# A change to a kernel

A Trainium2 kernel in raw Bass. Each change is traced through the code before it is run; then its result is given, and at the end why.

## The inputs

From the reference program:

~~~python
kernel_name = 'mk_early_fusion_d1_tok_img1024_r4_230333'
~~~

The reference program's inputs, by name, type and shape:

~~~text
x: float32 [64, 3, 96, 96]
txt: float32 [64, 32, 256]
L0_tok_W_lin: float32 [256, 768]
L0_tok_b_lin: float32 [256]
L0_tok_class_token: float32 [1, 1, 256]
L0_tok_position_embeddings: float32 [1, 37, 256]
L0_attn_W_dq: float32 [256, 64]
L0_attn_W_uq: float32 [64, 256]
L0_attn_q_ln_g: float32 [64]
L0_attn_q_ln_b: float32 [64]
L0_attn_W_dkv: float32 [256, 64]
L0_attn_W_ukv: float32 [64, 512]
L0_attn_kv_ln_g: float32 [64]
L0_attn_kv_ln_b: float32 [64]
L0_attn_W_o: float32 [256, 256]
L0_ffn_w12: float32 [8, 1024, 256]
L0_ffn_w3: float32 [8, 256, 512]
L0_ffn_gate_w: float32 [8, 256]
~~~

## The kernel

This version passes the check below. Parts that the changes do not touch are left out, as marked.

~~~python
import concourse.bass as bass
from concourse import mybir
from contextlib import ExitStack
P = 128
BATCH, IMG, TXT = 64, 36, 32
S = 1 + IMG + TXT
TOKENS = BATCH * S
TOKEN_TILES = -(-TOKENS // P)
PADDED = TOKEN_TILES * P
D = 256
F = 768
FK = F // P
DK = D // P
IMG_TOKENS = BATCH * IMG
PER_TILE = P // IMG
EMB = PER_TILE * IMG
IMG_TILES = -(-BATCH // PER_TILE)
HEADS, DH = 16, 16
PAIR = 2 * S
PAIRS = HEADS // 2
ROWS = 8
SLOTS = -(-S // ROWS)
KEYS = [3 * ROWS, 6 * ROWS, S]
OFFSETS = [3 * sum(KEYS[:k]) for k in range(3)]
WIDTH = 3 * sum(KEYS)
REACH = S + SLOTS * ROWS
PROJ = D // 4
E = 8
TOP = 2
HID = 512
HK = HID // P
TILES = (TOKENS * TOP - E) // P + E
# ... lines 33 to 36 left out
def build(nc, patches, txt, w_lin, b_lin, cls, pos, w_down, gamma, beta, w_uq, w_uk, w_uv, w_o, w12, w3, gate, out):
# ... lines 38 to 42 left out
    h_rows = nc.dram_tensor("h_rows", [PADDED, D], fp32, kind="Internal").ap()
    normed_rows = nc.dram_tensor("normed_rows", [PADDED, D], fp32, kind="Internal").ap()
    ctx = ExitStack()
    with ctx:
        def sem(name):
            return ctx.enter_context(nc.semaphore(name))
        def sb(stack, name, shape, dt=fp32):
            return stack.enter_context(nc.sbuf_tensor(name, shape, dt))
        def ps(stack, name, shape, dt=fp32):
            return stack.enter_context(nc.psum_tensor(name, shape, dt))
# ... lines 53 to 55 left out
        ident = sb(ctx, "ident", [P, P])
        consts_ready = sem("consts_ready")
        pads_cleared = sem("pads_cleared")
        until_gate(nc, sb, ps, sem, locals())
        route_and_experts(nc, ctx, sb, ps, sem, locals())
def until_gate(nc, sb, ps, sem, env):
    with ExitStack() as ctx:
# ... lines 63 to 70 stand in the diff
        zero_rows = sb(ctx, "zero_rows", [P, D])
        c_t = sb(ctx, "c_t", [P, PADDED])
        rows = sb(ctx, "rows", [P, TOKEN_TILES, D])
        o_t = sb(ctx, "o_t", [P, DK, PADDED])
        v_sb = [sb(ctx, f"v_sb{n}", [S, HEADS // 2, 4, DH]) for n in range(4)]
        p_t = [sb(ctx, f"p_t{n}", [S, SLOTS * P]) for n in range(2)]
        env = {**env, **locals()}
        embed(nc, sb, ps, sem, env)
        compress(nc, sb, ps, sem, env)
        attention(nc, sb, ps, sem, env)
        output(nc, sb, ps, sem, env)
def after(eng, semaphore, value):
    if not (isinstance(value, int) and value <= 0):
        eng.wait_ge(semaphore, value)
# ... lines 85 to 100 left out
def embed(nc, sb, ps, sem, env):
    ALU, ACT = env["ALU"], env["ACT"]
    patches, txt, h_rows, ident = (env[n] for n in ("patches", "txt", "h_rows", "ident"))
    w_down_sb, gamma_sb, beta_sb, absorbed, w_v, w_o_sb, gate_sb, minus_half, o_t, v_sb, p_t = (
        env[n] for n in ("w_down_sb", "gamma_sb", "beta_sb", "absorbed", "w_v", "w_o_sb",
                         "gate_sb", "minus_half", "o_t", "v_sb", "p_t"))
    consts_ready, zero_rows = env["consts_ready"], env["zero_rows"]
    by_batch = h_rows[0:TOKENS, :].rearrange("(b s) d -> b s d", s=S)
    with ExitStack() as ctx:
# ... lines 110 to 114 left out
        cls_sb = sb(ctx, "cls_sb", [BATCH, D])
        cls_pos_sb = sb(ctx, "cls_pos_sb", [BATCH, D])
        ps_emb = [ps(ctx, f"ps_emb{n}", [P, 512])[0:EMB, 0:D] for n in range(2)]
        patch_in = [sem(f"patch_in{n}") for n in range(3)]
        w_lin_in, small_in, base_in = sem("w_lin_in"), sem("small_in"), sem("base_in")
        emb_mm, emb_added = sem("emb_mm"), sem("emb_added")
# ... lines 121 to 130 stand in the diff
            return min(PER_TILE, BATCH - t * PER_TILE)
        @block.sync
        def _(sp):
            sp.dma_start(w_lin_sb[:, :, :], env["w_lin"].rearrange("(k p) d -> p k d", p=P)).then_inc(w_lin_in, 16)
            for t in range(IMG_TILES):
                n = batches(t) * IMG
                if t >= 3:
                    sp.wait_ge(emb_mm, t - 2)
                at = t * FK * EMB
                sp.dma_start(patch_sb[t % 3][:, 0:FK * n], patches[:, at:at + FK * n]).then_inc(patch_in[t % 3], 16)
                if t == 1:
                    sp.dma_start(w_down_sb[:, :, :],
# ... lines 143 to 150 stand in the diff
                                 env["gate"].rearrange("(k p) e -> p k e", p=P)).then_inc(small_in, 16)
# ... lines 152 to 158 stand in the diff
            pool.memset(ident[:, :], 0.0).then_inc(consts_ready, 1)
            pool.wait_ge(consts_ready, 3)
            pool.affine_select(out=ident[:, :], in_=ident[:, :], compare_op=ALU.not_equal, fill=1.0, base=0,
                               pattern=[[-1, P]], channel_multiplier=1).then_inc(consts_ready, 1)
            for n in range(4):
# ... lines 164 to 172 stand in the diff
        def _(act):
            act.dma_start(wq_heads[:, :, :], env["w_uq"]).then_inc(heads_in, 16)
            act.dma_start(wk_heads[:, :, :], env["w_uk"]).then_inc(heads_in, 16)
            act.dma_start(base_sb[:, :], env["b_lin"].to_broadcast([EMB, D])).then_inc(base_in, 16)
            for n in range(PER_TILE):
                act.dma_start(img_pos_sb[n * IMG:(n + 1) * IMG, :], env["pos"][1:1 + IMG, :]).then_inc(base_in, 16)
# ... lines 179 to 188 stand in the diff
                act.wait_ge(emb_added, t + 1)
                for n in range(batches(t)):
# ... lines 191 to 193 left out
            for n in range(2):
                act.wait_ge(emb_stored[n], 16 * sum(batches(t) for t in range(n, IMG_TILES, 2)))
# ... lines 196 to 207 left out
                                  ALU.add).then_inc(emb_added, 1)
        @block.tensor
# ... lines 210 to 219 stand in the diff
                pe.wait_ge(patch_in[t % 3], 16 * (t // 3 + 1))
                if t >= 2:
                    pe.wait_ge(emb_added, t - 1)
                for k in range(FK):
                    mm = pe.matmul(ps_emb[t % 2][0:n, :], patch_sb[t % 3][:, k * n:(k + 1) * n], w_lin_sb[:, k, :],
                                   start=(k == 0), stop=(k == FK - 1))
                mm.then_inc(emb_mm, 1)
def compress(nc, sb, ps, sem, env):
    ALU, ACT = env["ALU"], env["ACT"]
    h_rows, rows, ident, minus_half, w_down_sb, gamma_sb, beta_sb, c_t = (
        env[n] for n in ("h_rows", "rows", "ident", "minus_half", "w_down_sb", "gamma_sb", "beta_sb", "c_t"))
    with ExitStack() as ctx:
# ... lines 232 to 250 left out
        N = TOKEN_TILES
        HEAD, ALL = 7, N + 4
# ... lines 253 to 259 left out
        def _(sp):
            def body(s, quarter, active):
                par = quarter % 2
                if active(0):
                    if not isinstance(s, int) or s >= 2:
                        sp.wait_ge(loaded[par], parity_count(1, s - 2, par))
                    src = h_rows[s * P:(s + 1) * P, :] if isinstance(s, int) else h_rows[bass.ds(s * P, P), :]
                    sp.dma_start(row_of(rows, s), src).then_inc(loaded[par], 16)
# ... lines 268 to 297 left out
        def _(pe):
            def body(s, quarter, active):
                par = quarter % 2
                if active(2):
                    pe.wait_ge(xt_copied, s - 1)
                    after(pe, cn_ready, s - 5)
                    for k in range(DK):
                        mm = pe.matmul(ps_down[(quarter - 2) % 4], xn_t[par][:, k, :], w_down_sb[:, k, :], start=(k == 0),
                                       stop=(k == DK - 1))
                    mm.then_inc(down_done, 1)
                if active(4):
                    pe.wait_ge(cn_ready, s - 3)
                    after(pe, ct_copied, s - 5)
                    pe.transpose(ps_ct[par], cn[par][:, :], ident[:, :]).then_inc(ct_done, 1)
                if active(1):
                    pe.wait_ge(xn_ready, s)
                    after(pe, xt_copied, s - 2)
                    for k in range(DK):
                        mm = pe.transpose(ps_xt[1 - par][:, k, :], xn[1 - par][:, k * P:(k + 1) * P], ident[:, :])
                    mm.then_inc(xt_done, 1)
            run(pe, body)
        @block.vector
        def _(dve):
            def body(s, quarter, active):
# ... lines 322 to 326 left out
                if active(1):
                    dve.wait_ge(rstd1_done, s)
                    after(dve, xt_done, s - 2)
                    dve.tensor_scalar(xn[1 - par][:, :], row_of(rows, s - 1), mv1[1 - par][:, 0:1],
                                      rstd1[1 - par][:, 0:1], ALU.subtract, ALU.mult).then_inc(xn_ready, 1)
# ... lines 332 to 360 left out
def attention(nc, sb, ps, sem, env):
    ALU, ACT, AX = env["ALU"], env["ACT"], env["AX"]
    absorbed, w_v, c_t, o_t, v_sb, p_t, ident = (
# ... lines 364 to 370 stand in the diff
        lane_i = sb(ctx, "lane_i", [P, 2], env["i32"])
        lane = sb(ctx, "lane", [P, 3])
        masked = sb(ctx, "masked", [P, WIDTH])
        probs = [sb(ctx, f"probs{n}", [P, WIDTH]) for n in range(4)]
        row_max = sb(ctx, "row_max", [P, SLOTS])
        row_sum = sb(ctx, "row_sum", [P, SLOTS])
        inv_sum = [sb(ctx, f"inv_sum{n}", [P, SLOTS]) for n in range(2)]
# ... lines 378 to 385 stand in the diff
        v_done, v_copied = sem("v_done"), sem("v_copied")
        scores_done = sem("scores_done")
        zero_marked, masked_done, max_done, shifted, exp_done = (
            sem("zero_marked"), sem("masked_done"), sem("max_done"), sem("shifted"), sem("exp_done"))
# ... lines 390 to 396 stand in the diff
                body(s, s % 4, lambda k: 0 <= s - k < BATCH)
        def by_slot(tile, k):
            return tile[:, OFFSETS[k]:OFFSETS[k] + 3 * KEYS[k]].rearrange("p (j c) -> p j c", j=3)
        @block.sync
        def _(sp):
            out, zero_rows, pads_cleared = (env[n] for n in ("out", "zero_rows", "pads_cleared"))
            W3, early_in = env["W3"], sem("early_in")
# ... lines 404 to 411 stand in the diff
                                 env["w3"][e].rearrange("(c p) d -> p c d", p=P)).then_inc(early_in, 16)
                    sp.dma_start(env["W12"][0][:, e * 2 * HID:(e + 1) * 2 * HID],
                                 env["w12"][e, 0:P, :]).then_inc(early_in, 16)
            sp.wait_ge(early_in, 16 * E * 2)
            sp.dma_start(out[PADDED:OUT_ROWS, :], zero_rows[0:OUT_ROWS - PADDED, 0:D]).then_inc(pads_cleared, 16)
            sp.wait_ge(pads_cleared, 16)
        @block.gpsimd
        def _(pool):
# ... lines 420 to 423 left out
            def body(s, quarter, active):
                par = quarter % 2
                if active(3):
# ... lines 427 to 430 left out
                    for k in range(3):
                        last = pool.tensor_tensor(
                            by_slot(x, k), by_slot(x, k),
                            inv_sum[1 - par][:, 3 * k:3 * k + 3].unsqueeze(2).to_broadcast([P, 3, KEYS[k]]), ALU.mult)
                    last.then_inc(probs_ready, 1)
            run(pool, body)
        @block.scalar
        def _(act):
# ... lines 439 to 446 stand in the diff
                    for a in range(2):
                        last = act.activation(
                            g_sb[quarter // 2][:, a, :, h:h + 2, :].rearrange("p j h q -> p h j q"),
# ... lines 450 to 486 stand in the diff
            def body(s, quarter, active):
# ... lines 488 to 558 stand in the diff
        def _(dve):
            dve.wait_ge(ranks_made, 4)
# ... lines 561 to 570 left out
            def body(s, quarter, active):
                par = quarter % 2
                if active(2):
                    b, x = s - 2, probs[(quarter - 2) % 4]
                    dve.wait_ge(scores_done, b + 1)
                    dve.scalar_tensor_tensor(masked[:, :], ps_s[par][:, 0:WIDTH], 0.0, blocked[:, :], ALU.is_equal,
                                             ALU.max).then_inc(zero_marked, 1)
                if active(3):
                    b3, x3 = s - 3, probs[(quarter - 3) % 4]
                    dve.wait_ge(exp_done, b3 + 1)
                    for k in range(3):
                        last = dve.tensor_reduce(row_sum[:, 3 * k:3 * k + 3], by_slot(x3, k), AX.X, ALU.add)
# ... lines 583 to 589 stand in the diff
                    dve.wait_ge(sum_done, b3 + 1)
                    after(dve, probs_ready, s - 4)
# ... lines 592 to 604 left out
def output(nc, sb, ps, sem, env):
    ALU, ACT = env["ALU"], env["ACT"]
    normed_rows = env["normed_rows"]
    out, rows, scores_all, ident, minus_half, w_o_sb, gate_sb, o_t = (
        env[n] for n in ("out", "rows", "scores_all", "ident", "minus_half", "w_o_sb", "gate_sb", "o_t"))
    with ExitStack() as ctx:
# ... lines 611 to 628 left out
        N = TOKEN_TILES
        HEAD, ALL = 7, N + 4
# ... lines 631 to 637 left out
        def _(sp):
            def body(s, par, active):
                if active(1):
                    sp.wait_ge(h_out_ready, s)
                    b = s - 1
                    dst = out[b * P:(b + 1) * P, :] if isinstance(b, int) else out[bass.ds(b * P, P), :]
                    sp.dma_start(dst, h_out[1 - par][:, :]).then_inc(h_stored[1 - par], 16)
                if active(2):
                    sp.wait_ge(xn2_ready, s - 1)
                    b = s - 2
                    dst = normed_rows[b * P:(b + 1) * P, :] if isinstance(b, int) else normed_rows[bass.ds(b * P, P), :]
                    sp.dma_start(dst, xn2[par][:, :]).then_inc(xn2_stored[par], 16)
# ... lines 650 to 662 left out
        def _(act):
            def body(s, par, active):
                if active(0):
                    after(act, wo_done, s - 1)
                    src = o_t[:, :, s * P:(s + 1) * P] if isinstance(s, int) else o_t[:, :, bass.ds(s * P, P)]
                    act.activation(o_tile[par][:, :, :], src, ACT.Copy).then_inc(o_ready, 1)
                if active(3):
                    act.wait_ge(x2t_done, s - 2)
                    after(act, gate_done, s - 4)
                    act.activation(xn2_t[1 - par][:, :, :], ps_x2t[1 - par], ACT.Copy).then_inc(x2t_copied, 1)
            run(act, body)
        @block.tensor
        def _(pe):
            def body(s, par, active):
                if active(0):
                    pe.wait_ge(o_ready, s + 1)
                    after(pe, h_out_ready, s - 1)
                    for k in range(DK):
                        mm = pe.matmul(ps_wo[par], o_tile[par][:, k, :], w_o_sb[:, k, :], start=(k == 0),
                                       stop=(k == DK - 1))
                    mm.then_inc(wo_done, 1)
                if active(2):
                    pe.wait_ge(xn2_ready, s - 1)
                    after(pe, x2t_copied, s - 3)
                    for k in range(DK):
                        mm = pe.transpose(ps_x2t[par][:, k, :], xn2[par][:, k * P:(k + 1) * P], ident[:, :])
                    mm.then_inc(x2t_done, 1)
                if active(3):
                    pe.wait_ge(x2t_copied, s - 2)
                    after(pe, gate_copied, s - 4)
                    for k in range(DK):
                        mm = pe.matmul(ps_gate[1 - par], xn2_t[1 - par][:, k, :], gate_sb[:, k, :], start=(k == 0),
                                       stop=(k == DK - 1))
                    mm.then_inc(gate_done, 1)
            run(pe, body)
        @block.vector
        def _(dve):
            def body(s, par, active):
# ... lines 701 to 706 left out
                if active(2):
# ... lines 708 to 710 left out
                    dve.tensor_scalar(xn2[par][:, :], h_out[par][:, :], mv2[par][:, 0:1], rstd2[par][:, 0:1], ALU.subtract,
                                      ALU.mult).then_inc(xn2_ready, 1)
# ... lines 713 to 716 left out
                if active(4):
                    b = s - 4
                    dve.wait_ge(gate_done, b + 1)
                    dst = (scores_all[:, b, :] if isinstance(b, int)
                           else scores_all[:, bass.ds(b, 1), :].rearrange("p a e -> p (a e)"))
                    dve.tensor_copy(dst, ps_gate[par]).then_inc(gate_copied, 1)
# ... lines 723 to 727 left out
def route_and_experts(nc, outer, sb, ps, sem, env):
# ... lines 729 to 734 stand in the diff
        tie_rank = sb(ctx, "tie_rank", [P, E])
        before = sb(ctx, "before", [P, P])
        ones = sb(ctx, "ones", [P, P])
        iota_i = sb(ctx, "iota_i", [P, P], i32)
        token_i = sb(ctx, "token_i", [P, NT], i32)
        first = [sb(ctx, f"first{n}", [P, NT, E]) for n in range(TOP)]
        work = sb(ctx, "work", [P, NT, E])
# ... lines 742 to 745 left out
        both = sb(ctx, "both", [P, NT, E])
# ... lines 747 to 751 left out
        slot_f = sb(ctx, "slot_f", [P, TOP, NT])
        slot_i = sb(ctx, "slot_i", [P, TOP, NT], i32)
        tile_no = sb(ctx, "tile_no", [P, TILES])
        token_f = sb(ctx, "token_f", [P, NT])
        prob = sb(ctx, "prob", [P, TOP, NT])
        slot_tile_i = sb(ctx, "slot_tile_i", [P, TOP, NT], i32)
        slot_tile = sb(ctx, "slot_tile", [P, TOP, NT])
# ... lines 759 to 766 stand in the diff
        target_i = sb(ctx, "target_i", [P, TILES], i32)
        tile_expert = sb(ctx, "tile_expert", [1, TILES])
        tile_expert_i = sb(ctx, "tile_expert_i", [1, TILES], i32)
# ... lines 770 to 772 left out
        x_t = [sb(ctx, f"x_t{n}", [P, DK, P]) for n in range(2)]
# ... lines 774 to 784 left out
        ps_owner = ps_h[1][:, 0, 0:2 * TILES]
# ... lines 786 to 795 left out
        w_staged, gate_done = sem("w_staged"), sem("moe_gate_done")
# ... lines 797 to 810 stand in the diff
        block = ctx.enter_context(nc.Block())
        @block.gpsimd
        def _(pool):
            pool.iota(token_i[:, :], pattern=[[P, NT]], base=1, channel_multiplier=1).then_inc(made, 1)
            pool.iota(iota_i[:, 0:E], pattern=[[-1, E]], base=E, channel_multiplier=0).then_inc(made, 1)
            pool.iota(iota_i[:, E:E + TILES], pattern=[[1, TILES]], base=0, channel_multiplier=0).then_inc(made, 1)
# ... lines 817 to 819 left out
            pool.wait_ge(made, 6)
# ... lines 821 to 831 stand in the diff
                pool.indirect_dma_start(
                    out=x_in[par][:, :], out_offset=None, in_=normed_rows[:, :],
                    in_offset=bass.IndirectOffsetOnAxis(ap=source[par][:, 0:1], axis=0),
# ... lines 835 to 838 left out
            def body(s, par, active):
                if active(-AHEAD):
                    known = s + AHEAD + 1 if isinstance(s, int) else pool.to_reg(s + AHEAD + 1)
                    turned = s + 1 if isinstance(s, int) else pool.to_reg(s + 1)
                    pool.wait_ge(slots_ready, 1)
                    pool.wait_ge(source_known, known)
                    pool.wait_ge(xt_done, turned)
# ... lines 846 to 861 left out
            pool.wait_ge(y_added, 16 * TILES)
        @block.vector
        def _(dve):
# ... lines 865 to 878 left out
            scores = scores_all
            for n in range(TOP):
# ... lines 881 to 885 left out
                if n == 0:
                    link(dve.scalar_tensor_tensor(rest[:, :, :], first[0][:, :, :], MASKED, scores_all[:, :, :],
                                                  ALU.mult, ALU.add))
                    scores = rest
            link(dve.tensor_tensor(both[:, :, :], first[0][:, :, :], first[1][:, :, :], ALU.add))
            dve.memset(both[TOKENS - (NT - 1) * P:P, NT - 1, :], 0.0).then_inc(both_ready, 1)
# ... lines 892 to 912 left out
            for n in range(TOP):
                link(dve.tensor_tensor(work[:, :, :], work2[:, :, :], first[n][:, :, :], ALU.mult))
# ... lines 915 to 918 left out
            link(dve.tensor_copy(slot_tile[:, :, :], slot_tile_i[:, :, :]))
# ... lines 920 to 940 stand in the diff
            link(dve.tensor_scalar(pad_row[:, :], owner[:, :], 0.0, trash_row[:, 0:1], ALU.is_equal, ALU.mult))
# ... lines 942 to 944 left out
            def column(table, t):
                return table[:, t:t + 1] if isinstance(t, int) else table[:, bass.ds(t, 1)]
            for n in range(AHEAD):
                dve.tensor_copy(source[n][:, :], column(source_i, n)).then_inc(source_known, 1)
            def body(s, par, active):
# ... lines 950 to 952 left out
                if active(1):
# ... lines 954 to 957 left out
                    dve.tensor_tensor(hidden_t[1 - par][:, :, :].rearrange("p c t -> p (c t)"), gated[:, :],
                                      ps_h[1 - par][:, 1, :], ALU.mult).then_inc(hidden_ready, 1)
                if active(2):
# ... lines 961 to 967 left out
                    dve.tensor_scalar(y_sb[par][:, :], ps_y[par][:, 0:D], weight[par][:, 0:1], None,
                                      ALU.mult).then_inc(y_ready, 1)
            peeled = run_steps(dve, body, HEAD, END, TILES)
            for s in range(END, ALL):
                peeled(s, TILES)
        @block.scalar
        def _(act):
            for k in range(1, DK):
                for e in range(E):
                    act.dma_start(W12[k][:, e * 2 * HID:(e + 1) * 2 * HID],
# ... lines 978 to 983 stand in the diff
                    after(act, h_done, s - 1)
                    act.activation(x_t[par][:, :, :], ps_xt[:, :, :], ACT.Copy).then_inc(xt_copied, 1)
                if active(0):
                    expert = expert_of(act, s)
                    after(act, h_done, s - 1)
                    for k in range(DK):
                        last = act.activation(w_tile[par][:, k, :], W12[k][:, bass.ds(expert * (2 * HID), 2 * HID)], ACT.Copy)
# ... lines 991 to 998 left out
            for s in range(END, ALL):
                peeled(s, TILES)
        @block.tensor
        def _(pe):
            pe.wait_ge(both_ready, 1)
            pe.wait_ge(made, 7)
# ... lines 1005 to 1018 stand in the diff
                if active(2):
                    down_expert = expert_of(pe, s - 2)
                if active(0):
                    pe.wait_ge(x_loaded[par], 16 * (s // 2 + 1) if isinstance(s, int) else (s - par + 2) * 8)
                    after(pe, xt_copied, s)
                    for k in range(DK):
                        mm = pe.transpose(ps_xt[:, k, :], x_in[par][:, k * P:(k + 1) * P], ident[:, :])
                    mm.then_inc(xt_done, 1)
                if active(1):
# ... lines 1028 to 1031 left out
                    for half in range(2):
                        for c in range(HK):
                            for k in range(DK):
                                mm = pe.matmul(ps_h[1 - par][:, half, c * P:(c + 1) * P],
                                               w_tile[1 - par][:, k, half * HID + c * P:half * HID + (c + 1) * P],
                                               x_t[1 - par][:, k, :], start=(k == 0), stop=(k == DK - 1))
                        mm.then_inc(h_done if half else gate_done, 1)
                if active(2):
# ... lines 1040 to 1042 left out
                    for c in range(HK):
                        mm = pe.matmul(ps_y[par][:, 0:D], hidden_t[par][:, c, :],
                                       W3[:, bass.ds(down_expert * (HK * D) + c * D, D)],
                                       start=(c == 0), stop=(c == HK - 1))
                    mm.then_inc(y_done, 1)
# ... lines 1048 to 1089 left out
~~~

## The check

Each version is built for the chip and then run in the instruction-level simulator with its race detector on. The run must end, and the outputs must be finite and agree with the reference within bounds. A version can fail by a data race, a semaphore race, a deadlock, NaN or inf, wrong values, a read of memory that it has not written, or a refusal by the build. The simulator fills memory that was never written with NaN and refuses most reads of bytes that still belong to an earlier tile.

## Change 1, to the kernel above

~~~diff
--- before.py
+++ after.py
@@ -63,8 +63,8 @@
         w_down_sb = sb(ctx, "w_down_sb", [P, DK, P])
         gamma_sb = sb(ctx, "gamma_sb", [P, 1])
         beta_sb = sb(ctx, "beta_sb", [P, 1])
-        absorbed = sb(ctx, "absorbed", [P, PAIRS, P])
-        w_v = sb(ctx, "w_v", [P, D])
+        absorbed = sb(ctx, "absorbed", [P, PAIRS // 2, P])
+        w_v = sb(ctx, "w_v", [P, P])
         w_o_sb = sb(ctx, "w_o_sb", [P, DK, D])
         gate_sb = sb(ctx, "gate_sb", [P, DK, E])
         minus_half = sb(ctx, "minus_half", [P, 2])
@@ -121,10 +121,10 @@
         emb_stored = [sem(f"emb_stored{n}") for n in range(2)]
         base_ready, rows_laid, zeros_made = sem("base_ready"), sem("rows_laid"), sem("zeros_made")
         rows_padded = sem("rows_padded")
-        SMALL = 6
+        SMALL = 7
         wq_heads = sb(ctx, "wq_heads", [DH, HEADS, PROJ])
         wk_heads = sb(ctx, "wk_heads", [DH, HEADS, PROJ])
-        ps_absorbed = [ps(ctx, f"ps_absorbed{n}", [P, 512])[0:PROJ, :] for n in range(2)]
+        ps_absorbed = ps(ctx, "ps_absorbed", [P, 512])
         heads_in, absorbed_done, absorbed_copied = sem("heads_in"), sem("absorbed_done"), sem("absorbed_copied")
         block = ctx.enter_context(nc.Block())
         def batches(t):
@@ -143,8 +143,9 @@
                                  env["w_down"].rearrange("(k p) d -> p k d", p=P)).then_inc(small_in, 16)
                     sp.dma_start(gamma_sb[:, :], env["gamma"]).then_inc(small_in, 16)
                     sp.dma_start(beta_sb[:, :], env["beta"]).then_inc(small_in, 16)
-                    sp.wait_ge(zeros_made, 1)
-                    sp.dma_start(w_v[PROJ:P, :], env["w_uv"]).then_inc(small_in, 16)
+                    for k in range(2):
+                        sp.dma_start(w_v[k * PROJ:(k + 1) * PROJ, :],
+                                     env["w_uv"][:, k * P:(k + 1) * P]).then_inc(small_in, 16)
                     sp.dma_start(w_o_sb[:, :, :],
                                  env["w_o"].rearrange("(k p) d -> p k d", p=P)).then_inc(small_in, 16)
                     sp.dma_start(gate_sb[:, :, :],
@@ -152,7 +153,6 @@
             sp.wait_ge(small_in, 16 * SMALL)
         @block.gpsimd
         def _(pool):
-            pool.memset(w_v[0:PROJ, :], 0.0).then_inc(zeros_made, 1)
             pool.memset(zero_rows[:, :], 0.0).then_inc(zeros_made, 1)
             pool.memset(minus_half[:, :], -0.5).then_inc(consts_ready, 1)
             pool.memset(o_t[:, :, TOKENS:PADDED], 0.0).then_inc(consts_ready, 1)
@@ -164,9 +164,7 @@
                 pool.memset(v_sb[n][:, :, :, :], 0.0).then_inc(consts_ready, 1)
             for n in range(2):
                 pool.memset(p_t[n][:, :], 0.0).then_inc(consts_ready, 1)
-            pool.wait_ge(consts_ready, 10)
-            pool.memset(absorbed[PROJ:P, :, :], 0.0).then_inc(consts_ready, 1)
-            pool.wait_ge(zeros_made, 2)
+            pool.wait_ge(zeros_made, 1)
             pool.dma_start(h_rows[TOKENS:PADDED, :], zero_rows[0:PADDED - TOKENS, 0:D]).then_inc(rows_padded, 16)
             pool.wait_ge(rows_padded, 16)
         @block.scalar
@@ -179,10 +177,9 @@
             act.dma_start(cls_sb[:, :], env["cls"].to_broadcast([BATCH, D])).then_inc(base_in, 16)
             act.dma_start(cls_pos_sb[:, :], env["pos"][0:1, :].to_broadcast([BATCH, D])).then_inc(base_in, 16)
             act.dma_start(by_batch[:, 1 + IMG:S, :], txt.rearrange("(b t) d -> b t d", t=TXT)).then_inc(rows_laid, 16)
-            for n in range(2):
-                act.wait_ge(absorbed_done, n + 1)
-                act.activation(absorbed[0:PROJ, n * (PAIRS // 2):(n + 1) * (PAIRS // 2), :],
-                               ps_absorbed[n].rearrange("p (h d) -> p h d", d=P), ACT.Copy).then_inc(absorbed_copied, 1)
+            act.wait_ge(absorbed_done, 1)
+            act.activation(absorbed[:, :, :].rearrange("p h d -> p (h d)"), ps_absorbed[:, :],
+                           ACT.Copy).then_inc(absorbed_copied, 1)
             act.wait_ge(base_ready, 2)
             act.dma_start(by_batch[:, 0, :], cls_sb[:, :]).then_inc(rows_laid, 16)
             for t in range(IMG_TILES):
@@ -210,10 +207,11 @@
         def _(pe):
             pe.wait_ge(heads_in, 32)
             for h in range(HEADS):
-                mm = pe.matmul(ps_absorbed[h // PAIRS][:, (h % PAIRS) * PROJ:(h % PAIRS + 1) * PROJ], wq_heads[:, h, :],
-                               wk_heads[:, h, :], start=True, stop=True)
-                if h % PAIRS == PAIRS - 1:
-                    mm.then_inc(absorbed_done, 1)
+                pair, o = h // 2, h % 2
+                part = slice(pair // 2 % 2 * PROJ, (pair // 2 % 2 + 1) * PROJ)
+                at = (pair // 4 * 2 + pair % 2) * P + o * PROJ
+                mm = pe.matmul(ps_absorbed[part, at:at + PROJ], wq_heads[:, h, :], wk_heads[:, h, :], start=True, stop=True)
+            mm.then_inc(absorbed_done, 1)
             pe.wait_ge(w_lin_in, 16)
             for t in range(IMG_TILES):
                 n = batches(t) * IMG
@@ -364,7 +362,8 @@
         env[n] for n in ("absorbed", "w_v", "c_t", "o_t", "v_sb", "p_t", "ident"))
     with ExitStack() as ctx:
         CHUNK = 4
-        kv_low = sb(ctx, "kv_low", [PROJ, 4 * CHUNK * S])
+        SPAN = CHUNK * S + REACH - PAIR
+        c_swap = sb(ctx, "c_swap", [P, 4, SPAN])
         g_sb = [sb(ctx, f"g_sb{n}", [P, 2, SLOTS, PAIRS, ROWS]) for n in range(2)]
         blocked = sb(ctx, "blocked", [P, WIDTH])
         key_rank = sb(ctx, "key_rank", [P, WIDTH], env["i32"])
@@ -378,8 +377,9 @@
         ps_s = [ps(ctx, f"ps_s{n}", [P, 512]) for n in range(2)]
         ps_g = [ps(ctx, f"ps_g{n}", [P, 512])[:, 0:2 * REACH].rearrange("p (h t) -> p h t", h=2) for n in range(2)]
         ps_pt = [ps(ctx, f"ps_pt{n}", [P, 512]) for n in range(2)]
-        ps_v = ps(ctx, "ps_v", [P, 512])[0:S, 0:D]
-        ps_o = ps(ctx, "ps_o", [P, 512])[:, 0:DK * SLOTS * ROWS].rearrange("p (u q) -> p u q", u=DK)
+        ps_vo = ps(ctx, "ps_vo", [P, 2, 512])
+        ps_v = ps_vo[0:S, :, 0:P]
+        ps_o = ps_vo[:, 1, D:D + DK * SLOTS * ROWS].rearrange("p (u q) -> p u q", u=DK)
         keys_in = [sem(f"keys_in{n}") for n in range(4)]
         ranks_made, lanes_made, blocked_made = sem("ranks_made"), sem("lanes_made"), sem("blocked_made")
         g_done, g_copied = sem("g_done"), sem("g_copied")
@@ -390,7 +390,7 @@
         sum_done, inv_done, probs_ready = sem("sum_done"), sem("inv_done"), sem("probs_ready")
         pt_done, pt_copied = sem("pt_done"), sem("pt_copied")
         o_done, o_copied = sem("o_done"), sem("o_copied")
-        ALL = BATCH + 5
+        ALL = BATCH + 6
         block = ctx.enter_context(nc.Block())
         def run(eng, body):
             for s in range(ALL):
@@ -404,8 +404,9 @@
             for c in range(BATCH // CHUNK):
                 if c >= 4:
                     sp.wait_ge(scores_done, (c - 3) * CHUNK)
-                at = c % 4 * CHUNK * S
-                sp.dma_start(kv_low[:, at:at + CHUNK * S], c_t[PROJ:P, c * CHUNK * S:(c + 1) * CHUNK * S]).then_inc(keys_in[c % 4], 16)
+                for k in range(2):
+                    sp.dma_start(c_swap[k * PROJ:(k + 1) * PROJ, c % 4, :],
+                                 c_t[(1 - k) * PROJ:(2 - k) * PROJ, c * CHUNK * S:c * CHUNK * S + SPAN]).then_inc(keys_in[c % 4], 16)
                 if 3 <= c < 3 + E:
                     e = c - 3
                     sp.dma_start(W3[:, e * HK * D:(e + 1) * HK * D].rearrange("p (c d) -> p c d", c=HK),
@@ -439,8 +440,7 @@
             def body(s, quarter, active):
                 par = quarter % 2
                 def copy_projected(k):
-                    n = 2 * s + k
-                    act.wait_ge(g_done, n + 1)
+                    act.wait_ge(g_done, s + 1)
                     if k == 0 and par == 0:
                         after(act, scores_done, s - 2)
                     h = 4 * par + 2 * k
@@ -450,37 +450,35 @@
                             ps_g[k][:, :, a * S:a * S + SLOTS * ROWS].rearrange("p h (j q) -> p h j q", q=ROWS), ACT.Copy)
                     last.then_inc(g_copied, 1)
                 def copy_turned(k):
-                    n = (s - 4) * 3 + k
-                    act.wait_ge(pt_done, n + 1)
+                    b = s - 5
+                    act.wait_ge(pt_done, 3 * b + k + 1)
                     if k == 0:
-                        after(act, o_done, s - 5)
-                    bank = (par + k) % 2
-                    act.activation(p_t[par][0:KEYS[k], 3 * k * P:(3 * k + 3) * P], ps_pt[bank][0:KEYS[k], 0:3 * P],
-                                   ACT.Copy).then_inc(pt_copied, 1)
-                if active(4):
+                        after(act, o_done, b - 1)
+                    act.activation(p_t[b % 2][0:KEYS[k], 3 * k * P:(3 * k + 3) * P],
+                                   ps_pt[(b + k) % 2][0:KEYS[k], 0:3 * P], ACT.Copy).then_inc(pt_copied, 1)
+                if active(5):
                     copy_turned(0)
                     copy_turned(1)
                 if active(0):
                     copy_projected(0)
-                if active(4):
+                    copy_projected(1)
+                if active(2):
+                    b = s - 2
+                    act.wait_ge(v_done, b + 1)
+                    after(act, o_done, b - 3)
+                    act.activation(v_sb[b % 4][:, :, 0:4:3, :].rearrange("p (k g) i d -> p k g i d", k=2),
+                                   ps_v.rearrange("p k (g i d) -> p k g i d", i=2, d=DH), ACT.Copy).then_inc(v_copied, 1)
+                if active(5):
                     copy_turned(2)
-                if active(0):
-                    copy_projected(1)
-                if active(2):
-                    act.wait_ge(v_done, s - 1)
-                    after(act, o_done, s - 5)
-                    act.activation(v_sb[(quarter - 2) % 4][:, :, 0:4:3, :],
-                                   ps_v.rearrange("p (g i d) -> p g i d", i=2, d=DH), ACT.Copy).then_inc(v_copied, 1)
-                if active(2):
-                    b = s - 2
+                if active(3):
+                    b = s - 3
                     act.wait_ge(shifted, b + 1)
-                    x = probs[(quarter - 2) % 4]
+                    x = probs[b % 4]
                     act.activation(x[:, :], x[:, :], ACT.Exp, scale=float(DH) ** -0.5).then_inc(exp_done, 1)
-                if active(4):
-                    b = s - 4
+                if active(5):
+                    b = s - 5
                     act.wait_ge(o_done, b + 1)
-                    dst = o_t[:, :, b * S:(b + 1) * S] if isinstance(b, int) else o_t[:, :, bass.ds(b * S, S)]
-                    act.activation(dst, ps_o[:, :, 0:S], ACT.Copy).then_inc(o_copied, 1)
+                    act.activation(o_t[:, :, b * S:(b + 1) * S], ps_o[:, :, 0:S], ACT.Copy).then_inc(o_copied, 1)
             run(act, body)
         @block.tensor
         def _(pe):
@@ -488,71 +486,77 @@
                 par = quarter % 2
                 def scores():
                     b, buf = s - 2, (quarter - 2) % 4 // 2
-                    if b % CHUNK == 0:
-                        pe.wait_ge(keys_in[b // CHUNK % 4], 16 * (b // (4 * CHUNK) + 1))
-                    pe.wait_ge(g_copied, s * 2 - 2 if par else s * 2)
+                    pe.wait_ge(g_copied, s * 2 - 2 if b % 2 else s * 2)
                     after(pe, masked_done, b - 1)
                     for j in range(SLOTS):
                         k = j // 3
                         col = OFFSETS[k] + (j % 3) * KEYS[k]
                         for o in range(2):
                             half = slice(o * PROJ, (o + 1) * PROJ)
-                            at = b * S if o else b % (4 * CHUNK) * S
-                            keys = (c_t if o else kv_low)[half, at:at + KEYS[k]]
                             mm = pe.matmul(ps_s[par][half, col:col + KEYS[k]],
-                                           g_sb[buf][half, par, j, :, :].rearrange("p h q -> p (h q)"), keys,
-                                           start=True, stop=True)
+                                           g_sb[buf][half, par, j, :, :].rearrange("p h q -> p (h q)"),
+                                           keys_of(b, o, KEYS[k]), start=True, stop=True)
                     mm.then_inc(scores_done, 1)
-                def project(k):
+                def keys_of(b, o, width):
+                    if o:
+                        return c_t[PROJ:P, b * S:b * S + width]
+                    at = b % CHUNK * S
+                    return c_swap[0:PROJ, b // CHUNK % 4, at:at + width]
+                def project():
+                    if s % CHUNK == 0:
+                        pe.wait_ge(keys_in[s // CHUNK % 4], 32 * (s // (4 * CHUNK) + 1))
                     pair = s - par
-                    after(pe, g_copied, 2 * s + k - 1)
+                    at = pair % CHUNK * S
+                    after(pe, g_copied, 2 * s)
                     for h in range(2):
-                        mm = pe.matmul(ps_g[k][:, h, :], absorbed[:, 4 * par + 2 * k + h, :], c_t[:, pair * S:pair * S + REACH],
-                                       start=True, stop=True)
+                        pe.matmul(ps_g[0][:, h, :], absorbed[0:PROJ, 2 * par + h, :], c_t[0:PROJ, pair * S:pair * S + REACH],
+                                  start=True, stop=True)
+                        mm = pe.matmul(ps_g[1][:, h, :], absorbed[PROJ:P, 2 * par + h, :],
+                                       c_swap[PROJ:P, pair // CHUNK % 4, at:at + REACH], start=True, stop=True)
                     mm.then_inc(g_done, 1)
                 def values():
                     b = s - 2
                     after(pe, v_copied, b)
-                    pe.matmul(ps_v, c_t[:, b * S:(b + 1) * S], w_v[:, :], start=True,
-                              stop=True).then_inc(v_done, 1)
+                    after(pe, o_copied, b - 3)
+                    for k in range(2):
+                        mm = pe.matmul(ps_v[:, k, :], keys_of(b, k, S), w_v[k * PROJ:(k + 1) * PROJ, :], start=True, stop=True)
+                    mm.then_inc(v_done, 1)
                 def turn(k):
-                    n = (s - 4) * 3 + k
+                    b = s - 5
                     if k == 0:
-                        pe.wait_ge(probs_ready, s - 3)
-                    after(pe, pt_copied, n - 1)
+                        pe.wait_ge(probs_ready, b + 1)
+                    after(pe, pt_copied, 3 * b + k - 1)
                     for j in range(3):
                         at = OFFSETS[k] + j * KEYS[k]
-                        mm = pe.transpose(ps_pt[(par + k) % 2][0:KEYS[k], j * P:(j + 1) * P],
-                                          probs[quarter % 4][:, at:at + KEYS[k]], ident[:, :])
+                        mm = pe.transpose(ps_pt[(b + k) % 2][0:KEYS[k], j * P:(j + 1) * P],
+                                          probs[b % 4][:, at:at + KEYS[k]], ident[:, :])
                     mm.then_inc(pt_done, 1)
                 def times_v():
-                    b = s - 4
-                    pe.wait_ge(v_copied, b + 1)
+                    b = s - 5
+                    pe.wait_ge(v_copied, min(b + 4, BATCH))
                     pe.wait_ge(pt_copied, 3 * b + 3)
                     after(pe, o_copied, b)
-                    turned = p_t[par][:, :].rearrange("k (j c q) -> k j c q", j=SLOTS, q=ROWS)
+                    turned = p_t[b % 2][:, :].rearrange("k (j c q) -> k j c q", j=SLOTS, q=ROWS)
                     for u in range(DK):
                         for i in range(2):
                             for g in range(4):
                                 mm = pe.matmul(ps_o[32 * g:32 * g + 32, u, :],
-                                               v_sb[quarter % 4][:, 4 * u + g, 2 * i:2 * i + 2, :],
+                                               v_sb[b % 4][:, 4 * u + g, 2 * i:2 * i + 2, :],
                                                turned[:, :, PAIRS * i + 4 * u + g, :],
                                                start=(i == 0), stop=(i == 1))
                     mm.then_inc(o_done, 1)
-                if active(2):
-                    scores()
-                if active(4):
+                if active(5):
                     turn(0)
                     turn(1)
                 if active(0):
-                    project(0)
-                if active(4):
+                    project()
+                if active(2):
+                    values()
+                if active(5):
                     turn(2)
-                if active(0):
-                    project(1)
-                if active(2):
-                    values()
-                if active(4):
+                if active(2):
+                    scores()
+                if active(5):
                     times_v()
             run(pe, body)
         @block.vector
@@ -583,7 +587,7 @@
                     last.then_inc(sum_done, 1)
                 if active(2):
                     dve.wait_ge(zero_marked, b + 1)
-                    after(dve, pt_done, (s - 5) * 3)
+                    after(dve, pt_done, (b - 3) * 3)
                     dve.scalar_tensor_tensor(x[:, :], masked[:, :], MASKED, ps_s[par][:, 0:WIDTH], ALU.mult,
                                              ALU.add).then_inc(masked_done, 1)
                 if active(3):
@@ -729,6 +733,7 @@
     fp32, i32, ALU, ACT, AX = env["fp32"], env["i32"], env["ALU"], env["ACT"], env["AX"]
     out, normed_rows, scores_all, ident = (env[n] for n in ("out", "normed_rows", "scores_all", "ident"))
     NT = TOKEN_TILES
+    BUNCH = 7
     ctx = ExitStack()
     with ctx:
         W12 = [*env["W12"], sb(ctx, "W12_1", [P, E * 2 * HID])]
@@ -759,8 +764,9 @@
         slot_row = sb(ctx, "slot_row", [P, TOP, NT])
         place_i = sb(ctx, "place_i", [P, P], i32)
         place = sb(ctx, "place", [P, P])
-        at_row = [sb(ctx, f"at_row{n}", [P, P]) for n in range(4)]
-        at_tile = [sb(ctx, f"at_tile{n}", [P, 2, TILES]) for n in range(4)]
+        at_row = [sb(ctx, f"at_row{n}", [P, BUNCH, P]) for n in range(2)]
+        in_tile = [sb(ctx, f"in_tile{n}", [P, BUNCH, TILES]) for n in range(2)]
+        at_tile = [sb(ctx, f"at_tile{n}", [P, BUNCH, 2, TILES]) for n in range(2)]
         owner = sb(ctx, "owner", [P, TILES])
         owner_p = sb(ctx, "owner_p", [P, TILES])
         source_i = sb(ctx, "source_i", [P, TILES], i32)
@@ -797,14 +803,16 @@
         h_done, silu_done, hidden_ready = sem("h_done"), sem("silu_done"), sem("hidden_ready")
         y_done, y_ready = sem("y_done"), sem("y_ready")
         source_known, weight_known, dest_known = sem("source_known"), sem("weight_known"), sem("dest_known")
-        row_marked, tile_marked, prob_marked = sem("row_marked"), sem("tile_marked"), sem("prob_marked")
-        slots_split, entry_added = sem("slots_split"), sem("entry_added")
+        row_marked, tile_marked = sem("row_marked"), sem("tile_marked")
+        token_marked, prob_marked = sem("token_marked"), sem("prob_marked")
+        slots_split, bunch_added = sem("slots_split"), sem("bunch_added")
         y_added = sem("y_added")
         AHEAD = 2
         HEAD, END, ALL = 8, TILES - 4, TILES + 2
-        ENTRIES = [(t, n) for t in range(NT) for n in range(TOP)]
-        def by_pool(i):
-            return i % 4 != 0
+        BUNCHES = [(t, n) for t in range(0, NT, BUNCH) for n in range(TOP)]
+        def spread(table, g, width):
+            t, n = BUNCHES[g]
+            return table[:, n, t:t + BUNCH].unsqueeze(2).to_broadcast([P, BUNCH, width])
         def expert_of(eng, t):
             at = tile_expert_i[0:1, t:t + 1] if isinstance(t, int) else tile_expert_i[0:1, bass.ds(t, 1)]
             return eng.value_load(at, min_val=0, max_val=E - 1)
@@ -821,11 +829,12 @@
             pool.affine_select(out=before[:, :], in_=ones[:, :], compare_op=ALU.is_gt, fill=0.0, base=0,
                                pattern=[[1, P]], channel_multiplier=-1).then_inc(made, 1)
             pool.wait_ge(slots_split, 1)
-            for i, (b, n) in enumerate(ENTRIES):
-                if by_pool(i):
-                    after(pool, entry_added, i - 3)
-                    pool.tensor_scalar(at_tile[i % 4][:, 1, :], tile_no[:, :], slot_tile[:, n, b:b + 1],
-                                       prob[:, n, b:b + 1], ALU.is_equal, ALU.mult).then_inc(prob_marked, 1)
+            for g, (t, n) in enumerate(BUNCHES):
+                pool.wait_ge(tile_marked, g + 1)
+                after(pool, bunch_added, g - 1)
+                pool.tensor_tensor(at_tile[g % 2][:, :, 0, :], in_tile[g % 2][:, :, :],
+                                   token_f[:, t:t + BUNCH].unsqueeze(2).to_broadcast([P, BUNCH, TILES]),
+                                   ALU.mult).then_inc(token_marked, 1)
             last_row = pool.to_reg(OUT_ROWS - 1)
             last_token = pool.to_reg(PADDED - 1)
             def gather(par):
@@ -920,21 +929,22 @@
             dve.scalar_tensor_tensor(slot_row[:, :, :], slot_tile[:, :, :], -float(P), slot_f[:, :, :],
                                      ALU.mult, ALU.add).then_inc(slots_split, 1)
             dve.wait_ge(slots_split, 1)
-            for i, (b, n) in enumerate(ENTRIES):
-                after(dve, entry_added, i - 3)
-                dve.tensor_scalar(at_row[i % 4][:, :], place[:, :], slot_row[:, n, b:b + 1], None,
+            places = place[:, :].unsqueeze(1).to_broadcast([P, BUNCH, P])
+            tiles = tile_no[:, :].unsqueeze(1).to_broadcast([P, BUNCH, TILES])
+            for g in range(len(BUNCHES)):
+                after(dve, token_marked, g - 1)
+                after(dve, prob_marked, (g - 1) * BUNCH)
+                dve.tensor_tensor(in_tile[g % 2][:, :, :], tiles, spread(slot_tile, g, TILES),
+                                  ALU.is_equal).then_inc(tile_marked, 1)
+                after(dve, bunch_added, g - 1)
+                dve.tensor_tensor(at_row[g % 2][:, :, :], places, spread(slot_row, g, P),
                                   ALU.is_equal).then_inc(row_marked, 1)
-                if not by_pool(i):
-                    dve.tensor_scalar(at_tile[i % 4][:, 1, :], tile_no[:, :], slot_tile[:, n, b:b + 1],
-                                      prob[:, n, b:b + 1], ALU.is_equal, ALU.mult)
-                dve.tensor_scalar(at_tile[i % 4][:, 0, :], tile_no[:, :], slot_tile[:, n, b:b + 1], token_f[:, b:b + 1],
-                                  ALU.is_equal, ALU.mult).then_inc(tile_marked, 1)
             link(dve.tensor_scalar(tile_expert[:, :], tile_no[0:1, :], tile_start[0:1, 1:2], None, ALU.is_ge))
             for e in range(2, E):
                 link(dve.scalar_tensor_tensor(tile_expert[:, :], tile_no[0:1, :], tile_start[0:1, e:e + 1],
                                               tile_expert[:, :], ALU.is_ge, ALU.add))
             dve.tensor_copy(tile_expert_i[:, :], tile_expert[:, :]).then_inc(tile_expert_ready, 1)
-            dve.wait_ge(entry_added, len(ENTRIES))
+            dve.wait_ge(bunch_added, len(BUNCHES))
             link(dve.tensor_copy(owner[:, :], ps_owner[:, 0:TILES]))
             link(dve.tensor_copy(owner_p[:, :], ps_owner[:, TILES:2 * TILES]))
             link(dve.tensor_scalar(source_i[:, :], owner[:, :], -1.0, 0.0, ALU.add, ALU.max))
@@ -978,6 +988,12 @@
                                   env["w12"][e, k * P:(k + 1) * P, :]).then_inc(weights_in, 16)
             act.wait_ge(gap_ready, 1)
             act.activation(small[:, :], small[:, :], ACT.Exp).then_inc(gap_exp, 1)
+            for g, (t, n) in enumerate(BUNCHES):
+                act.wait_ge(tile_marked, g + 1)
+                after(act, bunch_added, g - 1)
+                for i in range(BUNCH):
+                    act.activation(at_tile[g % 2][:, i, 1, :], in_tile[g % 2][:, i, :], ACT.Copy,
+                                   scale=prob[:, n, t + i:t + i + 1]).then_inc(prob_marked, 1)
             def body(s, par, active):
                 if active(0):
                     act.wait_ge(xt_done, s + 1)
@@ -1005,14 +1021,16 @@
             choice = both[:, :, :].rearrange("p b e -> p (b e)")
             pe.matmul(ps_prefix, before[:, :], choice, start=True, stop=True)
             pe.matmul(ps_total, ones[:, :], choice, start=True, stop=True).then_inc(prefix_done, 1)
-            for i, (b, n) in enumerate(ENTRIES):
-                real = min(P, TOKENS - b * P)
-                pe.wait_ge(row_marked, i + 1)
-                pe.wait_ge(tile_marked, i + 1)
-                after(pe, prob_marked, sum(by_pool(j) for j in range(i + 1)))
-                pe.matmul(ps_owner, at_row[i % 4][0:real, :],
-                          at_tile[i % 4][0:real, :, :].rearrange("p a t -> p (a t)"),
-                          start=(i == 0), stop=(i == len(ENTRIES) - 1)).then_inc(entry_added, 1)
+            for g, (t, n) in enumerate(BUNCHES):
+                pe.wait_ge(row_marked, g + 1)
+                pe.wait_ge(token_marked, g + 1)
+                for i in range(BUNCH):
+                    real = min(P, TOKENS - (t + i) * P)
+                    pe.wait_ge(prob_marked, g * BUNCH + i + 1)
+                    mm = pe.matmul(ps_owner, at_row[g % 2][0:real, i, :],
+                                   at_tile[g % 2][0:real, i, :, :].rearrange("p a t -> p (a t)"),
+                                   start=(g == 0 and i == 0), stop=(g == len(BUNCHES) - 1 and i == BUNCH - 1))
+                mm.then_inc(bunch_added, 1)
             pe.wait_ge(slots_ready, 1)
             pe.wait_ge(tile_expert_ready, 1)
             def body(s, par, active):
~~~

### Trace

1. Hunks in order.
   - `absorbed` becomes [128, 4, 128] and `w_v` [128, 128].
   - `SMALL` goes 6 to 7, and `ps_absorbed` becomes one bank.
   - `w_v` is loaded by two DMAs. The zero fills of `w_v` and `absorbed` go, with waits on `zeros_made` and `consts_ready`.
   - One ACT copy fills `absorbed`, and the PE head loop places heads by `part` and `at`.
   - `kv_low` becomes `c_swap` [128, 4, SPAN], with two DMAs per chunk on `keys_in`.
   - `ps_v` and `ps_o` move into `ps_vo` (two banks). `ALL` is BATCH+6, and the ACT and PE bodies are restaged.
   - Routing: `at_row`, `in_tile`, `at_tile` in bunches of 7, with new semaphores `token_marked` and `bunch_added`. Pool, DVE, ACT and PE loops change.

2. Constants: S=69, TOKENS=4416, 35 tiles, PADDED=4480, SLOTS=9, REACH=141, PAIR=138, SPAN=276+141-138=279, TILES=76, ten bunches.

3. Small loads: `w_down`, gamma, beta, two `w_v`, `w_o`, gate make 7, so 16*7 is reachable. Every byte of `w_v` is now loaded: 64 partitions by 128 columns, twice.

4. Zero fills. `zeros_made` reaches 1 by `zero_rows`, and pool waits for 1. `consts_ready` now ends at 10: 1 `minus_half`, 1 `o_t`, 2 `ident`, 4 `v_sb`, 2 `p_t`. Does another engine wait for 11, or for `absorbed_copied` 2? No printed line does; the left-out lines of embed cannot be settled here.

5. `absorbed`. Pairs 0,1 go to partitions 0:64 at columns 0,128; pairs 2,3 to 64:128 at the same columns; pairs 4,5 low at 256,384; pairs 6,7 high. The last end is 384+64+64=512, one bank. Each matmul is complete in itself, so a later start clears bits only, not data. ACT reads all [128, 512] after `absorbed_done` 1, posted by the last matmul; the Trainium skill's TensorE page says matmuls complete in program order. `absorbed[0:PROJ, 2*par+h]` is pair 4par+h and the high half is pair 4par+2+h, matching the old index 4par+2k+h. The old K=128 product had zeros in the high half, so K=64 gives the same sum.

6. `c_swap`. k=0 puts `c_t[64:128]` in the low half and k=1 puts `c_t[0:64]` in the high half. Hence `ps_g[1]` uses query latents from the high half, while scores and values with o=0 use key latents from the low half. Chunk 15 reads columns 4140 to 4419, below 4480. For the last pair in a chunk, at=138 and 138+141=279, exactly SPAN.

7. `keys_in`. PE waits `32 * (s // (4 * CHUNK) + 1)` at s%4==0: 32 at s=0, 64 at s=16, 128 at s=60. Both DMAs must finish for each total. The refill of chunk 4 waits `scores_done` 4, after PE has passed the wait for 32. Could an earlier project or values still be reading? Both precede scores of batch 3 on PE, whose matmuls complete in order. The semaphore cannot mix generations either.

8. Row tiles. `ps_g[0]` is written from rows 0:64 and `ps_g[1]` from rows 64:128, in separate banks. `ps_v[:, 0]` and `ps_v[:, 1]` are also separate banks. In scores the two row tiles share a bank but write partitions 0:64 and 64:128, different quadrants. No two row tiles meet in one bank and quadrant there.

9. The shared bank. `ps_o` is columns 256:400 of the second bank and `ps_v[:, 1]` is columns 0:128. Can PE write one while ACT reads the other?
   - Values at s waits `o_copied` s-5, which is every output copy through step s-1; at s=6 that is 1. It also waits `v_copied` s-2, all former value copies.
   - `times_v` at s waits `v_copied` min(s-1, 64), covering this step's value copy. At s=66 to 68 it is 64, which is the total.
   - Within `times_v` each g owns a quadrant and u finishes before the next start there. ACT's `ps_o` read waits `o_done`.
   The bank never has two users, and no open accumulation group is cleared.

10. Buffers. The copy into `v_sb[b % 4]` waits `o_done` b-3, so batch b-4 is consumed; `times_v` at s reads batch s-5 while s-2 is written, three apart. `p_t[b % 2]` waits `o_done` b-1, so b-2 is consumed. `ps_pt` parity is (b+k)%2, equal to that of 3b+k, and the wait is 3b+k-1. `probs` for b waits `pt_done` 3(b-3), so b-4 has been turned. `g_sb` reuse at even s waits `scores_done` s-2, so b=s-3 is done. Scores need `g_copied` 2s for even b and 2s-2 for odd; at s=64 that is 128, the total.

11. Is there a cycle? In a middle trip, s=20:
   - PE turn(0) for b=15 needs pool's result from its step 18.
   - Project needs `g_copied` 40, from ACT step 19. Values needs `o_copied` 15, the end of ACT step 19.
   - turn(2) needs `pt_copied` 46, ACT's first copy of step 20, which needs only turn(0) and `o_done` 14.
   - ACT's exp for b=17 needs `shifted` 18 from DVE step 19, which needs scores of PE step 19.
   - DVE step 20 needs `exp_done` 18, ACT step 20, whose earlier copies need only PE work ahead of scores.
   - `times_v` needs `v_copied` 19 and `pt_copied` 48, both before ACT's exp.
   Every edge points earlier. First trips: s=0 waits only keys; s=5 starts turning. Last: s=68 handles b=63, inside ALL=70.

12. The value copy's views. The destination `[:, :, 0:4:3, :]` splits 8 into k=2, g=4, giving [69,2,4,2,16]; the source matches. As written that is four free dims. Would it be refused? The destination folds k,g to 8 (steps 256 and 64), leaving three; the source folds to [2,128]. The Trainium skill's SBUF page describes an operand by a 4-D layout; the limit for ACTIVATE is not stated. This remains the main build doubt. fp32 reads of two PSUM banks are legal for ACT ("TRN2 allows reading multiple PSUM banks with single instruction").

13. Routing. DVE writes `in_tile[g % 2]` after `token_marked` g-1 and `prob_marked` 7(g-1), so both readers of g-2 are done. `at_row` waits `bunch_added` g-1. Pool and ACT wait `tile_marked` g+1 and `bunch_added` g-1, then write disjoint planes 0 and 1 of `at_tile`. PE waits `row_marked`, `token_marked` and `prob_marked` g*7+i+1. At g=9, i=6 the last is 70, the total. At g=2 everything needs bunch 0 only, which needs none of bunch 2. DVE then waits `bunch_added` 10.

14. Values there. `in_tile` is 0 or 1, so token and prob products equal the old ones. Tile 34 uses real=4416-4352=64. The start flag is set once and stop once at the last matmul. `prob` was already read by pool after `slots_split`; ACT's `tile_marked` wait comes after DVE's `slots_split` wait, so it is ordered. `token_f`'s writer is in left-out lines; DVE read it at this same place, and pool is now ordered behind DVE through `tile_marked`. Pool touches SBUF only, and ACT takes scale as a [P,1] pointer, as the skill permits.

15. Space: attention grows 48 bytes for `c_swap` and loses 2560. Routing grows 5120+4256+6080=15456 bytes; the full total cannot be formed, but the large printed tables (two `W12` and `W3`, 98304 bytes) leave wide room. PSUM in attention is 2+2+2+2=8 banks.

16. No certain fault was found. The riskiest new access is values writing the bank of `ps_o`, closed by `after(pe, o_copied, b - 3)` and by `pe.wait_ge(v_copied, min(b + 4, BATCH))`. Remaining doubts are the four-dim view and counts in unprinted lines. The forecast is a pass.

Verdict before the run: it passes the check (chance of passing: 83 in 100).

### Result

The version passed the check. It also gave the right result on a Trainium2 chip.

## Why change 1 passed

A near version failed with a data race:

~~~text
PsumBankConflict: PSUM bank conflict (core 0): Activation READ(ps_vo) and the earlier PE WRITE(ps_vo) both use PSUM bank 7, partitions 0-31, and nothing orders them: the earlier instruction is PE instruction #464 and engine Activation is only synchronized with PE instructions through #452.
Prior Instruction I-3551 :  PE Matmult out=[dt.float32@ps_vo_set+512:[[1024, 69], [1, 128]]] in=[dt.float32@w_v_set+8192:[[128, 64], [1, 128]], dt.float32@c_t_set+286996:[[4480, 64], [1, 69]]] start_tensor_calc=True stop_tensor_calc=True tile_size=(64, 128) tile_position=(64, 0)  update:S[v_done]++1
[cut]
~~~

From that version to this one:

~~~diff
--- before.py
+++ after.py
@@ -518,4 +518,5 @@
                     b = s - 2
                     after(pe, v_copied, b)
+                    after(pe, o_copied, b - 3)
                     for k in range(2):
                         mm = pe.matmul(ps_v[:, k, :], keys_of(b, k, S), w_v[k * PROJ:(k + 1) * PROJ, :], start=True, stop=True)
@@ -533,5 +534,5 @@
                 def times_v():
                     b = s - 5
-                    pe.wait_ge(v_copied, b + 1)
+                    pe.wait_ge(v_copied, min(b + 4, BATCH))
                     pe.wait_ge(pt_copied, 3 * b + 3)
                     after(pe, o_copied, b)
~~~

The delicate place is the second bank of `ps_vo`, which holds both `ps_v[:, 1]` (columns 0 to 127) and `ps_o` (columns 256 to 399). PE may not write one while ACT reads the other: the Trainium skill's PSUM page makes two engines on one bank and quadrant a collision, even at disjoint columns.

The near version's message names the PE write. Its `c_t` offset 286996 is 64*4480 + 276, and 276 is 4*69, so this is the k=1 matmul of `values()` for batch 4, at s=6. ACT is synchronized only through PE #452. Twelve matmuls or transposes lead from there to #464: three in `turn(0)`, three in `turn(1)`, four in `project()`, two in `values()`. So #452 is likely the last matmul of `times_v` at s=5, and the unordered read is likely ACT's `ps_o` copy of batch 0. The message does not name that read.

At s=6, b=4, `after(pe, o_copied, b - 3)` waits for 1, exactly that copy. In the other direction, `pe.wait_ge(v_copied, min(b + 4, BATCH))` makes `times_v` wait for the value copy of its own step: 4 at s=5. No run shows that second line alone as the cure.

The trace in hindsight. The forecast was right. Step 9 decided it: it found the shared bank and closed both directions, with `o_copied` 1 at s=6 and `v_copied` s-1 in `times_v`. The pass settles step 12's doubt: the build accepts the value copy's view. It also settles that SBUF space sufficed, where step 15 could form no full total and assumed "wide room". Step 4 rested on left-out lines of embed, and step 14 on the unseen writer of `token_f`. Part of step 11's DVE chain to `shifted` is unprinted too. The chip's right result is separate evidence from the simulator's pass.

To carry over. When two PSUM tensors are merged into one bank and share a quadrant, check that each PE write into either part waits for ACT's latest copy out of the other part, in both directions, even if the columns are disjoint.
